# A change to a kernel

A Trainium2 kernel in raw Bass. Each change is traced through the code before it is run; then its result is given, and at the end why.

## The inputs

From the reference program:

~~~python
kernel_name = 'mk_adaln_d1_jaxref_r4_66d669'
~~~

The reference program's inputs, by name, type and shape:

~~~text
L0_attn_hidden_states: float32 [16, 512, 256]
L0_attn_Wq: float32 [256, 256]
L0_attn_bq: float32 [256]
L0_attn_Wk: float32 [256, 256]
L0_attn_bk: float32 [256]
L0_attn_Wv: float32 [256, 256]
L0_attn_bv: float32 [256]
L0_attn_dist_emb: float32 [511, 16]
L0_attn_Wo: float32 [256, 256]
L0_attn_bo: float32 [256]
L0_attn_ln_gamma: float32 [256]
L0_attn_ln_beta: float32 [256]
L0_ffn_w_router: float32 [8, 256]
L0_ffn_b_router: float32 [8]
L0_ffn_w_experts: float32 [8, 256, 256]
L0_ffn_b_experts: float32 [8, 256]
L0_c: float32 [16, 256]
L0_wmod: float32 [256, 1536]
~~~

## The kernel

This version passes the check below. Parts that the changes do not touch are left out, as marked.

~~~python
from contextlib import ExitStack
import concourse.bass as bass
from concourse import mybir
F32 = mybir.dt.float32
BF16 = mybir.dt.bfloat16
U32 = mybir.dt.uint32
ALU = mybir.AluOpType
ACT = mybir.ActivationFunctionType
P = 128
NB, S, E = 16, 512, 256
H = 16
D = E // H
M = 256
KC = E // P
TT = S // P
NE = 8
EPS_LN = 1e-5
EPS_ATTN = 1e-12
A_PARTS = (0, 1, 2, 0, 1, 0)
B_PARTS = (0, 0, 0, 1, 1, 2)
ROWS = len(A_PARTS) * D
D_B_PARTS = (0, 0, 1, 1, 0, 2)
COPIED = 2 * D
LOADED = ((0, 0, 2 * D), (4 * D, 2 * D, D), (5 * D, 0, D))
# ... lines 25 to 32 stand in the diff
WIN = 2 * TB
RPITCH = NT * TB * TB + 1024
SA, CA1, GAG, GAB, SB, CB1, GB_ = range(7)
NMOD = 7
def later(engine, semaphore, value):
    if isinstance(value, int) and value <= 0:
        return
    engine.wait_ge(semaphore, value)
def rows_of(parts):
    runs, at = [], 0
# ... lines 43 to 49 left out
A_RUNS, B_RUNS = rows_of(A_PARTS), rows_of(B_PARTS)
def modulation(nc, ins, mod_d, tab_d):
    ctx = ExitStack()
    with ctx:
        def sb(name, shape, dt=F32):
            return ctx.enter_context(nc.sbuf_tensor(name, shape, dt))
        def sem(name):
            return ctx.enter_context(nc.semaphore(name))
# ... lines 58 to 86 left out
        stored = sem("m_stored")
        with nc.Block() as block:
# ... lines 89 to 114 left out
            def _(dve):
                done = [0, 0]
                def then(instruction):
                    done[0] += 1
                    instruction.then_inc(step, 1)
                    dve.wait_ge(step, done[0])
                def then_t(instruction):
                    done[1] += 1
                    instruction.then_inc(t_step, 1)
                    dve.wait_ge(t_step, done[1])
# ... lines 125 to 135 left out
                nc.vector.tensor_tensor(parts[:, 2, :], res[:], parts[:, 1, :], ALU.subtract).then_inc(table_done, 1)
# ... lines 137 to 153 left out
def inverse_root(nc, then, y, v, root_of, s, t):
    root_of()
    then(nc.vector.reciprocal(y, s))
    then(nc.vector.tensor_tensor(t, y, y, ALU.mult))
# ... lines 158 to 170 stand in the diff
        wv = sb("a_wv", [P, KC, E])
# ... lines 172 to 177 stand in the diff
        mv = sb("a_mv", [P, 2, TT, 2])
        var = sb("a_var", [P, 2, TT])
        root = sb("a_root", [P, 2, TT])
        inv = sb("a_inv", [P, 2, TT])
        tmp = sb("a_tmp", [P, 2, TT])
# ... lines 183 to 197 stand in the diff
        root_out = sem("a_root_out")
        step = sem("a_step")
        xn_done = sem("a_xn_done")
        h_step = sem("a_h_step")
        h_done = sem("a_h_done")
        tr_done = sem("a_tr_done")
# ... lines 204 to 220 stand in the diff
                for i, name in enumerate(("wq", "wk")):
                    sp.dma_start(wqk[:, i], ins[name].rearrange("(k p) n -> p k n", p=P)).then_inc(w_loaded, 16)
# ... lines 223 to 251 stand in the diff
                    b = 2 * pair + u
                    later(pool, h_done, b - 1)
                    pool.dma_start(x[:, u], x_v[b]).then_inc(x_loaded[u], 16)
                    pool.dma_start(md[:, u], mod_d[b, SA:CA1 + 1, :].partition_broadcast(P)).then_inc(x_loaded[u], 16)
                load(0, 0)
                load(0, 1)
# ... lines 258 to 264 stand in the diff
                    later(pool, tr_done, b - 1)
                    later(pool, h_stored[u], 16 * pair)
# ... lines 267 to 269 left out
                    nc.gpsimd.tensor_tensor(h[:, u], h[:, u], md[:, u, 0:1, :].to_broadcast([P, TT, E]),
                                            ALU.add).then_inc(h_done, 1)
# ... lines 272 to 281 left out
            def _(pe):
                pe.wait_ge(ident_done, 1)
                pe.wait_ge(w_loaded, 96)
                def turn(pair, u):
                    b = 2 * pair + u
                    pe.wait_ge(h_done, b + 1)
                    later(pe, hT_done, b)
                    for t in range(TT):
                        for c in range(KC):
# ... lines 291 to 306 stand in the diff
                    for t in range(TT):
                        for k in range(KC):
# ... lines 309 to 327 stand in the diff
                def take_root(pair, u):
                    b = 2 * pair + u
                    act.wait_ge(root_in, b + 1)
                    nc.scalar.activation(root[:, u], var[:, u], ACT.Sqrt).then_inc(root_out, 1)
# ... lines 332 to 369 stand in the diff
                NSTEP = 7
                def normalise(pair, u):
# ... lines 372 to 390 left out
                    for t in range(TT):
                        last = nc.vector.tensor_scalar(xn[:, u, t, :], x[:, u, t, :], mv[:, u, t, 0:1],
# ... lines 393 to 427 stand in the diff
            return ctx.enter_context(nc.sbuf_tensor(name, shape, dt))
        def sem(name):
            return ctx.enter_context(nc.semaphore(name))
        UNIT = 1024
        QL = UNIT // TB
        KR = UNIT // TB
        NU = TB * TB // UNIT
        HU = NU // 2
# ... lines 436 to 450 stand in the diff
        k_units = sem("d_k_units")
        k_out = sem("d_k_out")
        q_added = sem("d_q_added")
        r_stored = [[sem(f"d_r_stored{u}_{p}") for p in range(NP)] for u in range(2)]
        NCOL = ng * NT
        NTILE = NCOL * NT
# ... lines 457 to 461 left out
        with nc.Block() as block:
            @block.gpsimd
            def _(pool):
                def load_win(col, base, lc):
                    later(pool, q_units, NU * (NT * (col - 1) + lc + 1))
                    pool.dma_start(win[lc][:], tab_d[:, bass.ds(base + lc * TB, WIN)]).then_inc(win_loaded[lc], 16)
# ... lines 468 to 482 stand in the diff
                    return S - TB - (col % NT) * TB
                for lc in range(NT):
                    load_win(0, base(0), lc)
                for u in range(2):
# ... lines 487 to 505 stand in the diff
                        load_win(col + 1, base(col + 1), lc)
# ... lines 507 to 520 stand in the diff
                    if n % HU == 0 and lc == 0:
                        pe.wait_ge(k_copied[u], col + 1)
                    if n == 0:
                        pe.wait_ge(win_loaded[lc], 16 * (col + 1))
# ... lines 525 to 531 stand in the diff
                    for lc in range(NT):
                        more = not (last and lc == NT - 1)
                        for n in range(NU + LEAD):
                            if n < NU:
                                q_unit(col, lc, n)
                            if n >= LEAD and more:
                                k_unit(col + (lc + 1) // NT, (lc + 1) % NT, n - LEAD)
                for n in range(NU):
                    k_unit(0, 0, n)
# ... lines 541 to 552 stand in the diff
                        act.wait_ge(k_units, NU * tile + n + 1)
                        if n == 0:
                            for p in range(NP):
# ... lines 556 to 570 stand in the diff
            def _(dve):
                def column(col, last=False):
                    for lc in range(NT):
                        tile = NT * col + lc
                        dve.wait_ge(k_out, NU * (tile + 1))
                        for n in range(NU):
                            dve.wait_ge(q_units, NU * tile + n + 1)
                            part = r[lc % 2][:, n * QL:(n + 1) * QL, :]
                            nc.vector.tensor_tensor(part, pq[n % 2][:], part, ALU.add).then_inc(q_added, 1)
                columns(dve, column)
            @block.sync
            def _(sp):
                def store(g, tile, u):
                    UP = NU // NP
                    for p in range(NP):
                        sp.wait_ge(q_added, NU * (g * NT * NT + tile) + UP * (p + 1))
                        part = TB // NP
                        to = r_d[g][tile // NT, :, bass.ds(tile % NT * TB * TB + p * part * TB, part * TB)]
                        sp.dma_start(to, r[u][:, p * part:(p + 1) * part, :].rearrange("n l r -> n (l r)")
                                     ).then_inc(r_stored[u][p], 16)
                for g in range(ng):
                    with sp.Fori(0, NT * NT // 2) as pair:
                        for u in range(2):
                            store(g, 2 * pair + u, u)
# ... lines 595 to 601 stand in the diff
            return ctx.enter_context(nc.sbuf_tensor(name, shape, dt))
        def ps(name, shape):
            return ctx.enter_context(nc.psum_tensor(name, shape, F32))
        def sem(name):
            return ctx.enter_context(nc.semaphore(name))
        GH = 4
        CT = P // GH
        U = 2 * GH
        RR = 4
        RING = 2
        SLOTS = 2 * H
        NH, NGR = nb * H, nb * H // GH
# ... lines 614 to 621 stand in the diff
        neg = sb("t_neg", [P, RING, TT, S])
        low = sb("t_low", [P, RING, TT])
        eT = sb("t_eT", [P, 2, GH, TT, TT, P])
        cs = sb("t_cs", [P, 2, S])
# ... lines 626 to 629 left out
        p_s = [ps(f"t_ps{i}", [P, S]) for i in range(2)]
# ... lines 631 to 634 left out
        ident_done = sem("t_ident_done")
# ... lines 636 to 665 left out
        with nc.Block() as block:
            @block.gpsimd
            def _(pool):
# ... lines 669 to 677 left out
                def copy_v(step, k):
                    G = 2 * step + k
# ... lines 680 to 700 left out
            def _(sp):
                def load_r(g, n, j):
                    later(sp, added, TT * (n - RR + 1))
                    for c in range(NT):
                        src = r_d[g][c, n - g * P, 0:NT * TB * TB].rearrange("(p x) -> p x", x=TT * TB)
                        sp.dma_start(r[:, j % RR, c].rearrange("p t r -> p (t r)"), src).then_inc(r_loaded[j % RR], 16)
                def load_v(b, k):
                    G = BG * b + k
# ... lines 709 to 712 left out
                def store(b, k):
                    sp.wait_ge(scaled, BG * b + k + 1)
                    for j in range(GH):
                        row = (GH * k + j) * D
                        sp.dma_start(cT_d[b, row:row + D, :], out[j * CT:j * CT + D, k % 2, :]
                                     ).then_inc(ctx_stored[k % 2], 16)
# ... lines 719 to 728 left out
                for g in range(NG):
                    first, last = g * GB // 2, (g + 1) * GB // 2 - 1
# ... lines 731 to 737 left out
                for k in range(BG - 3, BG):
                    store(nb - 1, k)
                for par in range(2):
                    sp.wait_ge(ctx_stored[par], STORE * NGR // 2)
            @block.tensor
            def _(pe):
# ... lines 744 to 751 stand in the diff
                        pe.wait_ge(pool_sub, 2 * n + t + 1)
                    else:
                        pe.wait_ge(act_sub, 2 * n + t - 1)
                    if t % 2 == 0:
                        later(pe, exped, 2 * n + t // 2 - 1)
                    for c in range(TT):
                        last = nc.tensor.transpose(p_t[t // 2][:, t % 2, c, :],
                                                   neg[:, j % RING, t, c * P:(c + 1) * P], ident[:])
                    last.then_inc(turned, 1)
# ... lines 761 to 783 left out
                def head(step, j):
                    n = U * step + j
                    fixed = isinstance(n, int)
                    for t in range(TT):
# ... lines 788 to 793 left out
                        G = 2 * step + k // GT - 1
                        if k % GT in (6, 10, 14) and (not fixed or 0 <= G < NGR):
                            weigh(G, (k // GT - 1) % 2, (k % GT - 6) // 4)
                        G = 2 * step + k // GT - 2
# ... lines 798 to 818 left out
            def _(dve):
# ... lines 820 to 838 left out
                def head(step, j):
                    n = U * step + j
                    fixed = isinstance(n, int)
                    for t in range(TT):
# ... lines 843 to 845 left out
                        G = 2 * step + k // GT - 2
# ... lines 847 to 852 left out
            def _(act):
                def subtract(n, j, t):
                    act.wait_ge(added, TT * n + t + 1)
                    nc.scalar.activation(neg[:, j % RING, t, :], neg[:, j % RING, t, :], ACT.Identity,
                                         bias=low[:, j % RING, t:t + 1], scale=-1.0).then_inc(act_sub, 1)
                def exp(n, j, half, G):
# ... lines 859 to 861 left out
                    to = eT[:, j // GH % 2, j % GH, :, 2 * half:2 * half + 2, :].rearrange("p c t q -> p t c q")
                    nc.scalar.activation(to, p_t[half][:], ACT.Exp, scale=(1.0 if half else -1.0)).then_inc(exped, 1)
                def empty(G, par):
                    act.wait_ge(weighed, TT * (G + 1))
                    later(act, scaled, G - 1)
                    nc.scalar.activation(cs[:, par, :], p_c[:], ACT.Copy).then_inc(emptied, 1)
                def head(step, j):
                    n = U * step + j
                    fixed = isinstance(n, int)
                    if not fixed or n < NH:
                        subtract(n, j, 2)
                    if not fixed or 1 <= n <= NH:
                        exp(n - 1, (j - 1) % U, 1, 2 * step + (j - 1) // GH)
                    if not fixed or n < NH:
                        subtract(n, j, 3)
# ... lines 877 to 889 stand in the diff
                        for j in range(U):
                            head(H // U * b + s, j)
                            piece, rest = divmod(U * s + j, 2)
                            if piece < len(pieces) and not rest and not last:
# ... lines 894 to 904 left out
def experts(nc, ins, mod_d, h_d, cT_d, out, nb=NB):
    ctx = ExitStack()
    with ctx:
        def sb(name, shape, dt=F32):
            return ctx.enter_context(nc.sbuf_tensor(name, shape, dt))
        def ps(name, shape):
            return ctx.enter_context(nc.psum_tensor(name, shape, F32))
        def sem(name):
            return ctx.enter_context(nc.semaphore(name))
        EP = NE // 2
        ident = sb("e_ident", [P, P])
# ... lines 916 to 942 left out
        at = sb("e_at", [P, TT, NE], U32)
        atf = sb("e_atf", [P, TT, NE])
        first = sb("e_first", [P, TT, NE])
# ... lines 946 to 958 left out
        ident_done = sem("e_ident_done")
# ... lines 960 to 1004 left out
        with nc.Block() as block:
# ... lines 1006 to 1071 left out
                def each(pair, u):
                    if not isinstance(pair, int) or 2 * pair + u + 2 < nb:
                        sums(pair + 1, u)
                    finish(pair, u)
# ... lines 1076 to 1082 left out
                def project(pair, u):
                    b = 2 * pair + u
                    pe.wait_ge(ctx_loaded[u], 16 * (pair + 1))
                    later(pe, bias_out, b)
                    for t in range(TT):
                        for k in range(KC):
                            last = nc.tensor.matmul(pA[:, t, :], cT[:, u, k, t * P:(t + 1) * P], wo[:, k, :],
                                                    start=(k == 0), stop=(k == KC - 1))
                    last.then_inc(attn_done, 1)
# ... lines 1092 to 1152 left out
                def each(pair, u):
                    body(pair, u)
# ... lines 1155 to 1159 left out
                def take_root(pair, u, i):
                    act.wait_ge(root_in, 2 * (2 * pair + u) + i + 1)
                    nc.scalar.activation(root[:], var[:], ACT.Sqrt).then_inc(root_out, 1)
                def empty(pair, u):
                    b = 2 * pair + u
                    act.wait_ge(h2_turned, b + 1)
                    later(act, x_unit, TT * EP * (b - 1))
                    nc.scalar.activation(h2T[:, u], pT[:], ACT.Copy).then_inc(h2T_out, 1)
# ... lines 1168 to 1201 left out
            def _(dve):
# ... lines 1203 to 1271 left out
                def combine(pair, u, t, first=0, last_n=NV):
# ... lines 1273 to 1276 left out
                    for n in range(first, last_n):
# ... lines 1278 to 1282 left out
                        nc.vector.scalar_tensor_tensor(even[:, u, t, :], pX[n][:, 0, :], m[:, 2 * n:2 * n + 1],
                                                       even[:, u, t, :], ALU.mult, ALU.add).then_inc(even_step, 1)
                        if n:
                            dve.wait_ge(odd_step, NV * tile + n)
                            nc.vector.scalar_tensor_tensor(odd[:, u, t, :], pX[n][:, 1, :], m[:, 2 * n + 1:2 * n + 2],
                                                           odd[:, u, t, :], ALU.mult, ALU.add).then_inc(odd_step, 1)
# ... lines 1289 to 1296 left out
                def each(pair, u):
                    nxt = (pair, 1) if u == 0 else (pair + 1, 0)
                    combine(pair, u, 0, 0, 2)
                    attn_norm(*nxt, lambda: combine(pair, u, 0, 2, NV))
                    combine(pair, u, 1)
                    x1_norm(*nxt)
                    combine(pair, u, 2)
                    combine(pair, u, 3, 0, 1)
                    route(*nxt)
                    combine(pair, u, 3, 1, NV)
                def after():
                    for t in range(TT):
                        combine(nb // 2 - 1, 1, t)
                batches(dve, before, each, after)
def program(nc, ins, out):
    def scratch(name, shape, dt=F32):
        return nc.dram_tensor(name, shape, dt, kind="Internal").ap()
    mod_d = scratch("mod_scratch", [NB, NMOD, E])
# ... lines 1315 to 1329 stand in the diff
    import concourse.bacc as bacc
    from concourse.bass_utils import run_bass_kernel_spmd
# ... lines 1332 to 1346 left out
    maps, ins = {}, {}
    for name, array in arrays.items():
        array = np.ascontiguousarray(array)
        maps["in_" + name] = array
        ins[name] = nc.dram_tensor("in_" + name, array.shape, mybir.dt.from_np(array.dtype), kind="ExternalInput").ap()
# ... lines 1352 to 1354 left out
~~~

## The check

Each version is built for the chip and then run in the instruction-level simulator with its race detector on. The run must end, and the outputs must be finite and agree with the reference within bounds. A version can fail by a data race, a semaphore race, a deadlock, NaN or inf, wrong values, a read of memory that it has not written, or a refusal by the build. The simulator fills memory that was never written with NaN and refuses most reads of bytes that still belong to an earlier tile. The race detector takes semaphore waits and drains, with what follows from them, as order. Queue order serves between TensorE's matmuls and transposes, except in the row-tile case below; on another engine it does not order a compute instruction's write after an earlier compute instruction's read, whatever the distance. It also counts as data races, when nothing orders them, two engines on one PSUM bank and 32-partition quadrant, reads included; two matmuls from different row tiles of one tiling mode into one bank and quadrant; and two Pool instructions in which different Q7 cores both read or both write the same 16 partitions, the cores being counted from each operand's start partition. A wait on an engine's compute instruction covers its earlier compute instructions. Most reads of SBUF or PSUM bytes last written under another tensor's name are refused, padding included.

## Change 1, to the kernel above

~~~diff
--- before.py
+++ after.py
@@ -25,8 +25,6 @@
 SD = 3 * D
 GB = P // H
 NG = NB // GB
-CW = 64
-NC = S // CW
 TB = 128
 NT = S // TB
 TAB = 2 * S
@@ -158,13 +156,13 @@
     then(nc.vector.tensor_tensor(t, t, v, ALU.mult))
     then(nc.vector.tensor_scalar(t, t, -0.5, 1.5, ALU.mult, ALU.add))
     then(nc.vector.tensor_tensor(y, y, t, ALU.mult))
-def projections(nc, ins, mod_d, h_d, qs_d, ks_d, qf_d, v_d, nb=NB):
+def projections(nc, ins, mod_d, h_d, n_d, rows_d, v_d, nb=NB):
     ctx = ExitStack()
     with ctx:
         def sb(name, shape, dt=F32):
             return ctx.enter_context(nc.sbuf_tensor(name, shape, dt))
-        def ps(name, shape):
-            return ctx.enter_context(nc.psum_tensor(name, shape, F32))
+        def ps(name, shape, dt=F32):
+            return ctx.enter_context(nc.psum_tensor(name, shape, dt))
         def sem(name):
             return ctx.enter_context(nc.semaphore(name))
         wqk = sb("a_wqk", [P, 2, KC, E])
@@ -172,6 +170,7 @@
         bqk = sb("a_bqk", [P, 2, KC])
         bv = sb("a_bv", [P, E])
         ident = sb("a_ident", [P, P])
+        identb = sb("a_identb", [P, P], BF16)
         x = sb("a_x", [P, 2, TT, E])
         md = sb("a_mod", [P, 2, 2, E])
         st = sb("a_stats", [P, 2, TT, 6])
@@ -183,15 +182,17 @@
         xn = sb("a_xn", [P, 2, TT, E])
         h = sb("a_h", [P, 2, TT, E])
         hT = sb("a_hT", [P, 2, KC, S])
-        q32 = sb("a_q32", [P, 2, KC, S])
         rest = sb("a_rest", [P, 2, KC, S])
         part = sb("a_part", [P, 2, 2, 3, KC, S], BF16)
         vs = sb("a_v", [P, 2, H, TT, D])
+        nat = sb("a_nat", [P, 2, SD, TT, P], BF16)
         pT = ps("a_pT", [P, KC, S])
-        pQ = ps("a_pQ", [P, 2, KC, S])
+        pQ = ps("a_pQ", [P, KC, S])
         pV = ps("a_pV", [P, TT, E])
+        pN = [ps(f"a_pN{i}", [P, TT, KC, P], BF16) for i in range(2)]
         w_loaded = sem("a_w_loaded")
         ident_zero = sem("a_ident_zero")
+        ident_step = sem("a_ident_step")
         ident_done = sem("a_ident_done")
         x_loaded = [sem(f"a_x_loaded{u}") for u in range(2)]
         root_in = sem("a_root_in")
@@ -204,17 +205,39 @@
         hT_done = sem("a_hT_done")
         qk_done = sem("a_qk_done")
         v_done = sem("a_v_done")
-        q32_done = sem("a_q32_done")
-        part0_done = sem("a_part0_done")
+        part_done = [sem(f"a_part_done{s}") for s in range(3)]
         rest_done = sem("a_rest_done")
-        part1_done = sem("a_part1_done")
-        part2_done = sem("a_part2_done")
         vs_done = sem("a_vs_done")
+        n_turned = sem("a_n_turned")
+        n_out_act = sem("a_n_out_act")
+        n_out_dve = sem("a_n_out_dve")
         h_stored = [sem(f"a_h_stored{u}") for u in range(2)]
-        q_stored = [sem(f"a_q_stored{u}") for u in range(2)]
+        rows_stored = [[sem(f"a_rows_stored{u}_{i}") for i in range(2)] for u in range(2)]
         v_stored = [sem(f"a_v_stored{u}") for u in range(2)]
+        n_stored = [[sem(f"a_n_stored{i}_{s}") for s in range(3)] for i in range(2)]
         x_v = ins["x"].rearrange("b (t p) e -> b p t e", p=P)
         h_v = h_d.rearrange("b (t p) e -> b p t e", p=P)
+        BY_DVE = (0, 2)
+        NA = 5
+        def n_out(b, i, s):
+            if (i, s) == BY_DVE:
+                return n_out_dve, b + 1
+            before = 3 * i + s
+            return n_out_act, NA * b + before + 1 - (1 if before > 2 else 0)
+        PG = GB // 2
+        def pairs(engine, each):
+            for u in range(2):
+                each(0, u, 0)
+            with engine.Fori(1, PG) as pair:
+                for u in range(2):
+                    each(pair, u, 0)
+            for u in range(2):
+                each(PG, u, 1)
+            with engine.Fori(PG + 1, nb // 2 - 1) as pair:
+                for u in range(2):
+                    each(pair, u, 1)
+            for u in range(2):
+                each(nb // 2 - 1, u, 1)
         with nc.Block() as block:
             @block.sync
             def _(sp):
@@ -223,29 +246,53 @@
                     sp.dma_start(bqk[:, i], ins["b" + name[1]]).then_inc(w_loaded, 16)
                 sp.dma_start(wv[:], ins["wv"].rearrange("(k p) n -> p k n", p=P)).then_inc(w_loaded, 16)
                 sp.dma_start(bv[:], ins["bv"].partition_broadcast(P)).then_inc(w_loaded, 16)
-                def store(pair, u):
-                    b = 2 * pair + u
-                    g, b8 = b // GB, b % GB
+                def store_nat(g, i):
+                    b = GB * g + GB - 1
+                    to = n_d[i][g].rearrange("r (p t) n -> p r (t n)", t=TT)
+                    for s in range(3):
+                        done, value = n_out(b, i, s)
+                        sp.wait_ge(done, value)
+                        sp.dma_start(to[:, s * D:(s + 1) * D, :],
+                                     nat[:, i, s * D:(s + 1) * D].rearrange("p r t n -> p r (t n)")
+                                     ).then_inc(n_stored[i][s], 16)
+                def store(pair, u, g):
+                    b = 2 * pair + u
                     sp.wait_ge(h_done, b + 1)
                     sp.dma_start(h_v[b], h[:, u]).then_inc(h_stored[u], 16)
+                    if g == 1 and isinstance(b, int) and b == GB:
+                        store_nat(0, 1)
                     sp.wait_ge(vs_done, b + 1)
                     sp.dma_start(v_d[b], vs[:, u].rearrange("p h t d -> p (h t d)")).then_inc(v_stored[u], 16)
-                    for i, dsts in enumerate((((qs_d, CW), (qf_d, S)), ((ks_d, CW),))):
-                        sp.wait_ge(part0_done, 2 * b + i + 1)
-                        sp.wait_ge(part1_done, 2 * b + i + 1)
-                        sp.wait_ge(part2_done, 2 * b + i + 1)
-                        for (dst, w), s, c in ((dw, s, c) for dw in dsts for s in range(3) for c in range(KC)):
-                                to = dst[g, :, b8, s * D + c * (D // KC):s * D + (c + 1) * (D // KC), :, :]
-                                sp.dma_start(to.rearrange("n d h w -> (d h) n w"),
-                                             part[:, u, i, s, c, :].rearrange("p (n w) -> p n w", w=w)
-                                             ).then_inc(q_stored[u], 16)
-                with sp.Fori(0, nb // 2) as pair:
+                    for i in range(2):
+                        for s in range(3):
+                            sp.wait_ge(part_done[s], 2 * b + i + 1)
+                        to = rows_d[i][b].rearrange("(c r) h w -> c (r h) w", c=3 * KC).rearrange("c p w -> p c w")
+                        sp.dma_start(to, part[:, u, i].rearrange("p s c w -> p (s c) w")).then_inc(rows_stored[u][i], 16)
+                def each(pair, u, g):
+                    store(pair, u, g)
+                for u in range(2):
+                    store(0, u, 0)
+                with sp.Fori(1, PG - 1) as pair:
                     for u in range(2):
-                        store(pair, u)
+                        store(pair, u, 0)
+                for u in range(2):
+                    store(PG - 1, u, 0)
+                store_nat(0, 0)
+                for u in range(2):
+                    store(PG, u, 1)
+                with sp.Fori(PG + 1, nb // 2) as pair:
+                    for u in range(2):
+                        store(pair, u, 1)
+                for i in range(2):
+                    store_nat(1, i)
                 for u in range(2):
                     sp.wait_ge(h_stored[u], 16 * (nb // 2))
                     sp.wait_ge(v_stored[u], 16 * (nb // 2))
-                    sp.wait_ge(q_stored[u], 16 * 18 * (nb // 2))
+                    for i in range(2):
+                        sp.wait_ge(rows_stored[u][i], 16 * (nb // 2))
+                for i in range(2):
+                    for s in range(3):
+                        sp.wait_ge(n_stored[i][s], 16 * NG)
             @block.gpsimd
             def _(pool):
                 def load(pair, u):
@@ -258,7 +305,9 @@
                 nc.gpsimd.memset(ident[:], 0.0).then_inc(ident_zero, 1)
                 pool.wait_ge(ident_zero, 1)
                 nc.gpsimd.affine_select(out=ident[:], in_=ident[:], compare_op=ALU.not_equal, fill=1.0,
-                                        base=0, pattern=[[-1, P]], channel_multiplier=1).then_inc(ident_done, 1)
+                                        base=0, pattern=[[-1, P]], channel_multiplier=1).then_inc(ident_step, 1)
+                pool.wait_ge(ident_step, 1)
+                nc.gpsimd.tensor_copy(identb[:], ident[:]).then_inc(ident_done, 1)
                 def modulate(pair, u):
                     b = 2 * pair + u
                     pool.wait_ge(xn_done, b + 1)
@@ -291,16 +340,16 @@
                             last = nc.tensor.transpose(pT[:, c, t * P:(t + 1) * P], h[:, u, t, c * P:(c + 1) * P],
                                                        ident[:])
                     last.then_inc(tr_done, 1)
-                def make_qk(pair, u):
-                    b = 2 * pair + u
-                    pe.wait_ge(hT_done, b + 1)
-                    for i in range(2):
-                        later(pe, q32_done, 2 * (b - 1) + i + 1)
-                        for c in range(KC):
-                            for k in range(KC):
-                                last = nc.tensor.matmul(pQ[:, i, c, :], wqk[:, i, k, c * P:(c + 1) * P],
-                                                        hT[:, u, k, :], start=(k == 0), stop=(k == KC - 1))
-                        last.then_inc(qk_done, 1)
+                def make_qk(pair, u, i):
+                    b = 2 * pair + u
+                    if i == 0:
+                        pe.wait_ge(hT_done, b + 1)
+                    later(pe, rest_done, 2 * b + i)
+                    for c in range(KC):
+                        for k in range(KC):
+                            last = nc.tensor.matmul(pQ[:, c, :], wqk[:, i, k, c * P:(c + 1) * P],
+                                                    hT[:, u, k, :], start=(k == 0), stop=(k == KC - 1))
+                    last.then_inc(qk_done, 1)
                 def make_v(pair, u):
                     b = 2 * pair + u
                     later(pe, vs_done, b)
@@ -309,19 +358,41 @@
                             last = nc.tensor.matmul(pV[:, t, :], hT[:, u, k, t * P:(t + 1) * P], wv[:, k, :],
                                                     start=(k == 0), stop=(k == KC - 1))
                     last.then_inc(v_done, 1)
-                def project(pair, u, more=True):
-                    make_qk(pair, u)
+                def turn_parts(pair, u, i):
+                    b = 2 * pair + u
+                    for s in range(3):
+                        pe.wait_ge(part_done[s], 2 * b + i + 1)
+                        j = 3 * i + s - 2
+                        out, value = n_out(b, j // 3, j % 3) if j >= 0 else n_out(b - 1, (j + 6) // 3, (j + 6) % 3)
+                        later(pe, out, value)
+                        for t in range(TT):
+                            for c in range(KC):
+                                src = part[:, u, i, s, c, :].rearrange("p (m t) -> p t m", t=TT)[:, t, :]
+                                last = nc.tensor.transpose(pN[(3 * i + s) % 2][:, t, c, :], src, identb[:])
+                        last.then_inc(n_turned, 1)
+                def project(pair, u, first=False, more=True):
+                    before = (pair, 0) if u == 1 else (pair - 1, 1)
+                    after = (pair, 1) if u == 0 else (pair + 1, 0)
+                    make_qk(pair, u, 0)
+                    if not first:
+                        turn_parts(*before, 1)
+                    make_v(pair, u)
+                    make_qk(pair, u, 1)
                     if more:
-                        turn(*((pair, 1) if u == 0 else (pair + 1, 0)))
-                    make_v(pair, u)
+                        turn(*after)
+                    turn_parts(pair, u, 0)
                 turn(0, 0)
                 for u in range(2):
-                    project(0, u)
+                    project(0, u, first=(u == 0))
                 with pe.Fori(1, nb // 2 - 1) as pair:
                     for u in range(2):
                         project(pair, u)
                 for u in range(2):
                     project(nb // 2 - 1, u, more=(u == 0))
+                turn_parts(nb // 2 - 1, 1, 1)
+            def empty_nat(nc_engine, i, s, b8, pN_of):
+                return nat[:, i, s * D:(s + 1) * D, :, bass.ds(b8 * H, H)].rearrange("p d t h -> p t d h"), \
+                    pN_of[:].rearrange("p t c (d h) -> p t (c d) h", h=H)
             @block.scalar
             def _(act):
                 act.wait_ge(w_loaded, 96)
@@ -332,38 +403,58 @@
                 def empty(pair, u):
                     b = 2 * pair + u
                     act.wait_ge(tr_done, b + 1)
-                    later(act, v_done, b - 1)
+                    later(act, qk_done, 2 * (b - 1))
                     nc.scalar.activation(hT[:, u], pT[:], ACT.Copy).then_inc(hT_done, 1)
-                def split(pair, u, more=True, more_roots=True):
-                    b = 2 * pair + u
-                    for i in range(2):
-                        act.wait_ge(qk_done, 2 * b + i + 1)
-                        later(act, rest_done, 2 * (b - 1) + i + 1)
-                        later(act, part0_done, 2 * (b - 1) + i + 1)
-                        for c in range(KC):
-                            last = nc.scalar.activation(q32[:, i, c, :], pQ[:, i, c, :], ACT.Identity,
-                                                        bias=bqk[:, i, c:c + 1])
-                        last.then_inc(q32_done, 1)
-                        act.wait_ge(q32_done, 2 * b + i + 1)
-                        later(act, q_stored[u], 16 * 18 * pair)
-                        nc.scalar.activation(part[:, u, i, 0], q32[:, i], ACT.Copy).then_inc(part0_done, 1)
+                def first_part(pair, u, i):
+                    b = 2 * pair + u
+                    act.wait_ge(qk_done, 2 * b + i + 1)
+                    later(act, rows_stored[u][i], 16 * pair)
+                    later(act, n_turned, 6 * (b - 2) + 3 * i + 3)
+                    for c in range(KC):
+                        last = nc.scalar.activation(part[:, u, i, 0, c, :], pQ[:, c, :], ACT.Identity,
+                                                    bias=bqk[:, i, c:c + 1])
+                    last.then_inc(part_done[0], 1)
+                def second_part(pair, u, i):
+                    b = 2 * pair + u
+                    act.wait_ge(rest_done, 2 * b + i + 1)
+                    nc.scalar.activation(part[:, u, i, 1], rest[:, i], ACT.Copy).then_inc(part_done[1], 1)
+                def empty_parts(pair, u, i, s, g):
+                    b = 2 * pair + u
+                    act.wait_ge(n_turned, 6 * b + 3 * i + s + 1)
+                    later(act, n_stored[i][s], 16 * g)
+                    to, src = empty_nat(act, i, s, b - GB * g, pN[(3 * i + s) % 2])
+                    nc.scalar.activation(to, src, ACT.Copy).then_inc(n_out_act, 1)
+                def each(pair, u, g, first=False, more=True, more_roots=True):
+                    before = (pair, 0) if u == 1 else (pair - 1, 1)
+                    after = (pair, 1) if u == 0 else (pair + 1, 0)
+                    late = 0 if isinstance(pair, int) and pair == PG and u == 0 else g
+                    first_part(pair, u, 0)
+                    if not first:
+                        empty_parts(*before, 1, 0, late)
+                        empty_parts(*before, 1, 1, late)
+                    second_part(pair, u, 0)
+                    if not first:
+                        empty_parts(*before, 1, 2, late)
+                    first_part(pair, u, 1)
                     if more:
-                        empty(*((pair, 1) if u == 0 else (pair + 1, 0)))
-                    for i in range(2):
-                        if i == 1 and more_roots:
-                            take_root(pair + 1, u)
-                        act.wait_ge(rest_done, 2 * b + i + 1)
-                        nc.scalar.activation(part[:, u, i, 1], rest[:, i], ACT.Copy).then_inc(part1_done, 1)
+                        empty(*after)
+                    empty_parts(pair, u, 0, 0, g)
+                    second_part(pair, u, 1)
+                    if more_roots:
+                        take_root(pair + 1, u)
+                    empty_parts(pair, u, 0, 1, g)
                 take_root(0, 0)
                 take_root(0, 1)
                 empty(0, 0)
-                for u in range(2):
-                    split(0, u)
-                with act.Fori(1, nb // 2 - 1) as pair:
-                    for u in range(2):
-                        split(pair, u)
-                for u in range(2):
-                    split(nb // 2 - 1, u, more=(u == 0), more_roots=False)
+                last_pair = nb // 2 - 1
+                def every(pair, u, g):
+                    fixed = isinstance(pair, int)
+                    each(pair, u, g, first=(fixed and pair == 0 and u == 0),
+                         more=not (fixed and pair == last_pair and u == 1),
+                         more_roots=not (fixed and pair == last_pair))
+                pairs(act, every)
+                for s in range(3):
+                    empty_parts(last_pair, 1, 1, s, 1)
             @block.vector
             def _(dve):
                 dve.wait_ge(w_loaded, 96)
@@ -393,35 +484,48 @@
                                                        inv[:, u, t:t + 1], ALU.subtract, ALU.mult)
                     last.then_inc(xn_done, 1)
                     assert count[0] == NSTEP
-                def split(pair, u, more=True):
-                    b = 2 * pair + u
-                    for i in range(2):
-                        dve.wait_ge(part0_done, 2 * b + i + 1)
-                        later(dve, part2_done, 2 * (b - 1) + i + 1)
-                        nc.vector.tensor_tensor(rest[:, i], q32[:, i], part[:, u, i, 0], ALU.subtract
-                                                ).then_inc(rest_done, 1)
-                    if more:
-                        normalise(pair + 1, u)
+                def take_rest(pair, u, i):
+                    b = 2 * pair + u
+                    dve.wait_ge(part_done[0], 2 * b + i + 1)
+                    later(dve, part_done[2], 2 * (b - 1) + i + 1)
+                    for c in range(KC):
+                        last = nc.vector.scalar_tensor_tensor(rest[:, i, c, :], pQ[:, c, :], bqk[:, i, c:c + 1],
+                                                              part[:, u, i, 0, c, :], ALU.add, ALU.subtract)
+                    last.then_inc(rest_done, 1)
+                def third_part(pair, u, i):
+                    b = 2 * pair + u
+                    dve.wait_ge(part_done[1], 2 * b + i + 1)
+                    nc.vector.tensor_tensor(part[:, u, i, 2], rest[:, i], part[:, u, i, 1], ALU.subtract
+                                            ).then_inc(part_done[2], 1)
+                def take_v(pair, u):
+                    b = 2 * pair + u
                     dve.wait_ge(v_done, b + 1)
                     later(dve, v_stored[u], 16 * pair)
                     for t in range(TT):
                         last = nc.vector.tensor_tensor(vs[:, u, :, t, :], pV[:, t, :].rearrange("p (h d) -> p h d", d=D),
                                                        bv[:].rearrange("p (h d) -> p h d", d=D), ALU.add)
                     last.then_inc(vs_done, 1)
-                    for i in range(2):
-                        dve.wait_ge(part1_done, 2 * b + i + 1)
-                        nc.vector.tensor_tensor(part[:, u, i, 2], rest[:, i], part[:, u, i, 1], ALU.subtract
-                                                ).then_inc(part2_done, 1)
+                def empty_parts(pair, u, g):
+                    b = 2 * pair + u
+                    i, s = BY_DVE
+                    dve.wait_ge(n_turned, 6 * b + 3 * i + s + 1)
+                    later(dve, n_stored[i][s], 16 * g)
+                    to, src = empty_nat(dve, i, s, b - GB * g, pN[(3 * i + s) % 2])
+                    nc.vector.tensor_copy(to, src).then_inc(n_out_dve, 1)
+                def each(pair, u, g):
+                    fixed = isinstance(pair, int)
+                    take_rest(pair, u, 0)
+                    third_part(pair, u, 0)
+                    take_v(pair, u)
+                    if not fixed or pair < nb // 2 - 1:
+                        normalise(pair + 1, u)
+                    take_rest(pair, u, 1)
+                    third_part(pair, u, 1)
+                    empty_parts(pair, u, g)
                 normalise(0, 0)
                 normalise(0, 1)
-                for u in range(2):
-                    split(0, u)
-                with dve.Fori(1, nb // 2 - 1) as pair:
-                    for u in range(2):
-                        split(pair, u)
-                for u in range(2):
-                    split(nb // 2 - 1, u, more=False)
-def distances(nc, tab_d, qs_d, ks_d, r_d, ng=NG):
+                pairs(dve, each)
+def distances(nc, tab_d, n_d, r_d, ng=NG):
     ctx = ExitStack()
     with ctx:
         def sb(name, shape, dt=F32):
@@ -436,15 +540,18 @@
         LEAD = 4
         NP = 8
         LOADS = 16 * len(LOADED)
-        q = [sb(f"d_q{u}", [ROWS, P, CW], BF16) for u in range(2)]
-        k = [sb(f"d_k{u}", [ROWS, P, CW], BF16) for u in range(2)]
+        NQ = 4
+        QW = TB // NQ
+        UQ = NU // NQ
+        q = [sb(f"d_q{c}", [ROWS, QW, P], BF16) for c in range(NQ)]
+        k = [sb(f"d_k{u}", [ROWS, TB // 2, P], BF16) for u in range(2)]
         win = [sb(f"d_win{i}", [ROWS, WIN], BF16) for i in range(NT)]
         r = [sb(f"d_r{u}", [P, TB, TB]) for u in range(2)]
         pq = [ctx.enter_context(nc.psum_tensor(f"d_pq{u}", [P, QL, TB], F32)) for u in range(2)]
         pk = [ctx.enter_context(nc.psum_tensor(f"d_pk{u}", [P, KR, TB], F32)) for u in range(2)]
-        q_loaded = [sem(f"d_q_loaded{u}") for u in range(2)]
+        q_loaded = [sem(f"d_q_loaded{c}") for c in range(NQ)]
         k_loaded = [sem(f"d_k_loaded{u}") for u in range(2)]
-        q_copied = [sem(f"d_q_copied{u}") for u in range(2)]
+        q_copied = [sem(f"d_q_copied{c}") for c in range(NQ)]
         k_copied = [sem(f"d_k_copied{u}") for u in range(2)]
         win_loaded = [sem(f"d_win_loaded{i}") for i in range(NT)]
         q_units = sem("d_q_units")
@@ -468,15 +575,16 @@
                 def load_k(col, u):
                     later(pool, k_units, NU * (NT * col - 1) + HU * (u + 1))
                     for row, stored, rows in LOADED:
-                        pool.dma_start(k[u][row:row + rows, :, :].rearrange("r (b h) w -> r b (h w)", b=GB),
-                                       ks_d[col // NT, (col % NT) * 2 + u][:, stored:stored + rows, :, :]
-                                       .rearrange("b r h w -> r b (h w)")).then_inc(k_loaded[u], 16)
+                        at = col % NT * TB + u * TB // 2
+                        pool.dma_start(k[u][row:row + rows, :, :].rearrange("r l n -> r (l n)"),
+                                       n_d[1][col // NT, stored:stored + rows, at:at + TB // 2, :]
+                                       .rearrange("r l n -> r (l n)")).then_inc(k_loaded[u], 16)
                 def copy(x, loaded, uses, copied):
                     pool.wait_ge(loaded, LOADS * uses)
-                    nc.gpsimd.tensor_copy(x[COPIED:2 * COPIED].rearrange("r n w -> r (n w)").bitcast(F32),
-                                          x[0:COPIED].rearrange("r n w -> r (n w)").bitcast(F32)).then_inc(copied, 1)
-                def copy_q(tile, u):
-                    copy(q[u], q_loaded[u], tile + 1, q_copied[u])
+                    nc.gpsimd.tensor_copy(x[COPIED:2 * COPIED].rearrange("r l n -> r (l n)").bitcast(F32),
+                                          x[0:COPIED].rearrange("r l n -> r (l n)").bitcast(F32)).then_inc(copied, 1)
+                def copy_q(tile, c):
+                    copy(q[c], q_loaded[c], tile + 1, q_copied[c])
                 def copy_k(col, u):
                     copy(k[u], k_loaded[u], col + 1, k_copied[u])
                 def base(col):
@@ -487,19 +595,22 @@
                     load_k(0, u)
                 for u in range(2):
                     copy_k(0, u)
-                copy_q(0, 0)
+                for c in range(NQ // 2):
+                    copy_q(0, c)
                 for tile in range(NTILE):
                     col, lc = tile // NT, tile % NT
                     more = col + 1 < NCOL
                     if lc == NT - 1 and more:
                         copy_k(col + 1, 0)
-                    copy_q(tile, 1)
+                    copy_q(tile, 2)
+                    copy_q(tile, 3)
                     if lc == NT - 1 and more:
                         copy_k(col + 1, 1)
                     if lc == NT - 2 and more:
                         load_k(col + 1, 0)
                     if tile + 1 < NTILE:
                         copy_q(tile + 1, 0)
+                        copy_q(tile + 1, 1)
                     if lc == NT - 2 and more:
                         load_k(col + 1, 1)
                     if more:
@@ -507,14 +618,14 @@
             @block.tensor
             def _(pe):
                 def q_unit(col, lc, n):
-                    u, tile = n // HU, NT * col + lc
-                    if n % HU == 0:
-                        pe.wait_ge(q_copied[u], tile + 1)
+                    c, tile = n // UQ, NT * col + lc
+                    if n % UQ == 0:
+                        pe.wait_ge(q_copied[c], tile + 1)
                     later(pe, q_added, NU * tile + n - 1)
                     for a in range(QL):
                         l = n * QL + a
                         rhs = bass.AP(win[lc], l + TB - 1, [[WIN, ROWS], [-1, TB]])
-                        last = nc.tensor.matmul(pq[n % 2][:, a, :], q[u][:, :, l % CW], rhs, start=True, stop=True)
+                        last = nc.tensor.matmul(pq[n % 2][:, a, :], q[c][:, l % QW, :], rhs, start=True, stop=True)
                     last.then_inc(q_units, 1)
                 def k_unit(col, lc, n):
                     u, tile = n // HU, NT * col + lc
@@ -525,7 +636,7 @@
                     later(pe, k_out, NU * tile + n - 1)
                     for a in range(KR):
                         c = n * KR + a
-                        last = nc.tensor.matmul(pk[n % 2][:, a, :], k[u][:, :, c % CW],
+                        last = nc.tensor.matmul(pk[n % 2][:, a, :], k[u][:, c % (TB // 2), :],
                                                 win[lc][:, TB - 1 - c:2 * TB - 1 - c], start=True, stop=True)
                     last.then_inc(k_units, 1)
                 def column(col, last=False):
@@ -541,12 +652,13 @@
                 columns(pe, column)
             @block.scalar
             def _(act):
-                def load_q(col, lc, u):
-                    later(act, q_units, NU * (NT * col + lc - 1) + HU * (u + 1))
+                def load_q(col, lc, c):
+                    later(act, q_units, NU * (NT * col + lc - 1) + UQ * (c + 1))
                     for row, stored, rows in LOADED:
-                        act.dma_start(q[u][row:row + rows, :, :].rearrange("r (b h) w -> r b (h w)", b=GB),
-                                      qs_d[col // NT, 2 * lc + u][:, stored:stored + rows, :, :]
-                                      .rearrange("b r h w -> r b (h w)")).then_inc(q_loaded[u], 16)
+                        at = lc * TB + c * QW
+                        act.dma_start(q[c][row:row + rows, :, :].rearrange("r l n -> r (l n)"),
+                                      n_d[0][col // NT, stored:stored + rows, at:at + QW, :]
+                                      .rearrange("r l n -> r (l n)")).then_inc(q_loaded[c], 16)
                 def fill(col, lc):
                     tile = NT * col + lc
                     for n in range(NU):
@@ -556,15 +668,15 @@
                                 later(act, r_stored[lc % 2][p], 16 * (NT // 2 * col + lc // 2))
                         nc.scalar.activation(r[lc % 2][:, :, n * KR:(n + 1) * KR], pk[n % 2][:].rearrange("p r l -> p l r"),
                                              ACT.Copy).then_inc(k_out, 1)
-                        if n % HU == HU - 1 - LEAD % HU and not (isinstance(tile, int) and tile == 0):
-                            load_q(col, lc, n // HU)
+                        if n % UQ == 0 and not (isinstance(tile, int) and tile == 0):
+                            load_q(col, lc, n // UQ)
                 def column(col, last=False):
                     for lc in range(1, NT):
                         fill(col, lc)
                     if not last:
                         fill(col + 1, 0)
-                for u in range(2):
-                    load_q(0, 0, u)
+                for c in range(NQ):
+                    load_q(0, 0, c)
                 fill(0, 0)
                 columns(act, column)
             @block.vector
@@ -595,7 +707,7 @@
                 for u in range(2):
                     for p in range(NP):
                         sp.wait_ge(r_stored[u][p], 16 * NTILE // 2)
-def attention(nc, qf_d, ks_d, v_d, r_d, cT_d, nb=NB):
+def attention(nc, rows_d, v_d, r_d, cT_d, nb=NB):
     ctx = ExitStack()
     with ctx:
         def sb(name, shape, dt=F32):
@@ -614,8 +726,8 @@
         BG = H // GH
         GT = GH * TT
         ident = sb("t_ident", [P, P])
-        qa = sb("t_qa", [ROWS, 1, SLOTS, S], BF16)
-        kb = sb("t_kb", [ROWS, NC, SLOTS, CW], BF16)
+        qa = sb("t_qa", [ROWS, SLOTS, S], BF16)
+        kb = sb("t_kb", [ROWS, SLOTS, S], BF16)
         vv = sb("t_v", [P, 2, GH, TT, D])
         vx = sb("t_vx", [P, 2, GH, TT, 2, D])
         r = sb("t_r", [P, RR, NT, TT, TB])
@@ -744,8 +856,8 @@
                 pe.wait_ge(ident_done, 1)
                 def score(n, j, t):
                     later(pe, added, TT * n + t - 1)
-                    lhs = qa[:, 0, n % SLOTS, :].rearrange("r (p t) -> r t p", t=TT)[:, t, :]
-                    nc.tensor.matmul(p_s[t % 2][:], lhs, kb[:, :, n % SLOTS, :],
+                    lhs = qa[:, n % SLOTS, :].rearrange("r (p t) -> r t p", t=TT)[:, t, :]
+                    nc.tensor.matmul(p_s[t % 2][:], lhs, kb[:, n % SLOTS, :],
                                      start=True, stop=True).then_inc(scored, 1)
                 def turn(n, j, t):
                     if t < 2:
@@ -877,13 +989,12 @@
                         exp(n, j, 0, 2 * step + j // GH)
                     if j % GH == GH - 1 and (not fixed or 7 <= n):
                         empty(2 * step + j // GH - 1, (j // GH - 1) % 2)
-                pieces = [(qa, qf_d, run) for run in A_RUNS] + [(kb, ks_d, run) for run in B_RUNS]
+                pieces = [(qa, rows_d[0], run) for run in A_RUNS] + [(kb, rows_d[1], run) for run in B_RUNS]
                 def load(b, piece):
                     u = b % 2
-                    g, b8 = b // GB, b % GB
                     tensor, src, (row, stored, rows) = pieces[piece]
-                    act.dma_start(tensor[row:row + rows, :, bass.ds(u * H, H), :].rearrange("r n h w -> r n (h w)"),
-                                  src[g, :, b8, stored:stored + rows, :, :].rearrange("n r h w -> r n (h w)")
+                    act.dma_start(tensor[row:row + rows, bass.ds(u * H, H), :].rearrange("r h w -> r (h w)"),
+                                  src[b, stored:stored + rows, :, :].rearrange("r h w -> r (h w)")
                                   ).then_inc(batch_loaded, 16)
                 def batch(b, last=False):
                     for s in range(H // U):
@@ -1315,15 +1426,14 @@
     tab_d = scratch("table_scratch", [ROWS, TAB], BF16)
     h_d = scratch("h_scratch", [NB, S, E])
     v_d = scratch("v_scratch", [NB, P, H, TT, D])
-    qs_d = scratch("q_chunks_scratch", [NG, NC, GB, SD, H, CW], BF16)
-    ks_d = scratch("k_chunks_scratch", [NG, NC, GB, SD, H, CW], BF16)
-    qf_d = scratch("q_rows_scratch", [NG, 1, GB, SD, H, S], BF16)
+    n_d = [scratch(f"{x}_by_place_scratch", [NG, SD, S, P], BF16) for x in "qk"]
+    rows_d = [scratch(f"{x}_rows_scratch", [NB, SD, H, S], BF16) for x in "qk"]
     cT_d = scratch("ctx_scratch", [NB, E, S])
     r_d = [scratch(f"r{g}_scratch", [NT, P, RPITCH]) for g in range(NG)]
     modulation(nc, ins, mod_d, tab_d)
-    projections(nc, ins, mod_d, h_d, qs_d, ks_d, qf_d, v_d)
-    distances(nc, tab_d, qs_d, ks_d, r_d)
-    attention(nc, qf_d, ks_d, v_d, r_d, cT_d)
+    projections(nc, ins, mod_d, h_d, n_d, rows_d, v_d)
+    distances(nc, tab_d, n_d, r_d)
+    attention(nc, rows_d, v_d, r_d, cT_d)
     experts(nc, ins, mod_d, h_d, cT_d, out)
 def kernel(**inputs):
     import numpy as np
~~~

### Trace

1. The diff in order.
- Constants: `CW` and `NC` go.
- `projections` buffers: `identb`, `nat` and `pN[2]` (bf16 PSUM) added; `q32` removed; `pQ` halved to [P, KC, S].
- Semaphores: `part_done[3]`, `n_turned`, `n_out_act`, `n_out_dve`, `rows_stored`, `n_stored`, `ident_step` added.
- Loop helper `pairs`, splitting batches at `PG` = 4.
- SP: `store` writes rows by one DMA per q/k, and `store_nat` writes `n_d` once per group.
- Pool: a copy to `identb`.
- PE: `make_qk` per i, `turn_parts`, and a new order in `project`.
- ACT: `first_part`, `second_part`, `empty_parts`, a new `each`.
- DVE: `take_rest`, `third_part`, `take_v`, `empty_parts`, a new `each`.
- `distances`: q in four quarters [96, 32, 128], k in two halves [96, 64, 128].
- `attention`: `qa` and `kb` as [96, 32, 512], one DMA per piece.
- `program`: new scratches and calls.

2. Space. PSUM: `pT`, `pQ` and `pV` take 4 KiB each, two banks apiece. Each `pN` is 4·2·128·2 = 2048 bytes, one bank. That makes 8 banks, which is all of them. SBUF: `nat` is 2·48·4·128·2 = 98304 bytes, `part` 24576, six buffers of 8192, and weights plus small buffers about 12 KiB. The sum is near 180 KiB against about 208 KiB usable, so it fits.

3. Is the bf16 transpose legal and correct in PSUM? `nc.tensor.transpose(pN[...][:, t, c, :], src, identb[:])` has bf16 data, identity and output. The Trainium skill's PSUM page says a transpose of 2-byte elements writes pairs as 4-byte words, which is right for unit step and even runs at a 4-byte start. Each output is 128 contiguous elements at a multiple of 256 bytes, so every pair is aligned. `identb` is written before `ident_done`, and PE waits for that.

4. Does the layout agree? `src` takes position m·4+t, and its output partition is m. `nat[m, i, s*D+(c d), t, b8*16+h]` goes to `"r (p t) n -> p r (t n)"`, so S = p·4+t matches. `distances` reads n = b8·16+h, the same order as the old (b h). Rows: `"(c r) h w -> c (r h) w"` with c = 6 and r = 8 gives partition d·16+h of chunk (s c), as before.

5. `n_out` counts. ACT order per batch is (0,0), (0,1), then in the next `each` (1,0), (1,1), (1,2). The values are 5b+1, 5b+2, 5b+3, 5b+4, 5b+5. `before + 1 - 1` for (1,0) gives 5b+3, which agrees. DVE takes (0,2) at b+1. PE's slot reuse two turns back: for 3i+s = 0, j = -2 maps to (b-1, 1, 1), which used `pN[0]`. At b = 0 the value is -1 and is skipped.

6. `hT` reuse: `later(act, qk_done, 2 * (b - 1))` replaces the wait on v. In `project`, `make_v(b-2)` precedes `make_qk(b-2, 1)`. TensorE matmuls complete in program order, so count 2(b-1) covers both readers. The removed v wait is thereby replaced.

7. `pQ` reuse: PE waits for `rest_done` at 2b+i. DVE's `take_rest` reads `pQ` only after `part_done[0]` reaches 2b+i+1, by which time ACT's read is over. The two readers are ordered on the bank, and PE follows both. `scalar_tensor_tensor` has just one PSUM tensor input.

8. `part` and `rest` reuse: `first_part` waits for `rows_stored[u][i]` at 16·pair and `n_turned` at 6(b-2)+3i+3. The second and third parts follow that through `rest_done` and `part_done[1]`. `rest[:, i]` waits for `part_done[2]` at 2(b-1)+i+1, which itself followed `second_part(b-1, i)`. Ordered.

9. Group change at b = 8. SP runs `store_nat(0, 0)` after batch 7, and `store_nat(0, 1)` inside `store(4, 0, 1)` after the h store. ACT's `each(4, 0, 1)` empties batch 7's (1, s) with `late` = 0, so column 7·16. Then (0, 0) of batch 8 waits for `n_stored[0][0]` at 16, given by the earlier store. No circular need appears there.

10. Are the roots still served in time? ACT previously waited only for rests before `take_root`, and DVE issued both rests before `normalise(pair + 1, u)`. The new DVE `each(0, 0, 0)` runs `take_rest(0,0,0)`, `third_part(0,0,0)`, `take_v(0,0)`, `normalise(1, 0)`, `take_rest(0,0,1)`. The new ACT order ends `first_part(0,0,1)`, `empty(0,1)`, `empty_parts(0,0,0,0,0)`, `second_part(0,0,1)`, `take_root(1, 0)`, `empty_parts(0,0,0,1,0)`.

11. Run the counts. ACT's prologue supplies roots only for batches 0 and 1, so `root_out` = 2. DVE reaches `normalise(1, 0)`, batch 2. Its `xn` needs `inv`, which `inverse_root` forms with `reciprocal(y, s)` from the root. The root is written solely by `take_root(1, 0)`, making `root_out` 3. Lines 372 to 390 are left out, so the wait itself is unseen. Yet a version that passes with the race detector must order that read after ACT's write, and `root_out` is incremented for nothing else.

12. ACT reaches `take_root(1, 0)` only past `act.wait_ge(rest_done, 2 * b + i + 1)` in `second_part(0,0,1)`, that is `rest_done` ≥ 2. DVE has given 1, from `take_rest(0,0,0)`. The second increment belongs to `take_rest(0,0,1)`, which sits behind `normalise(1, 0)` on the same queue. DVE waits for ACT's root and ACT waits for DVE's rest.

13. Could another engine break the cycle? Only `take_rest` increments `rest_done`, and only `take_root` increments `root_out`. ScalarE and VectorE queues are strict FIFO, so neither can step over. The cycle stands in the first batch on every schedule.

14. Remaining places. In `distances`, `q[c]` is refilled after `q_units` reaches UQ·(c+1) of the prior tile. The `load_q` threshold and `copy_q` counts are consistent with four quarters, and `win` is untouched. In `attention`, `qa[:, n % SLOTS, :]` and `kb` keep the same shapes per head. Nothing there comes earlier.

15. Weighing. Layouts, banks and reuse waits close. The certain fault is the order of `normalise(pair + 1, u)` before `take_rest(pair, u, 1)` on DVE, against `second_part(pair, u, 1)` before `take_root(pair + 1, u)` on ACT. The forecast is a deadlock in batch 0 of `projections`.

Verdict before the run: it deadlocks (chance of passing: 4 in 100).

### Result

The version deadlocked.

~~~text
DeadlockException: Deadlock detected!
simulate(): machine quiescent with 37 timeline(s) still parked — deadlock:
  core 0 I-1118: parked on SemWait { wait: SyncWait { sync_type: semaphore, id: 129, ant_name: Some("a_rest_done"), wait_mode: sem_ge_imm, wait_value: Some(2), wait_reg: None }, receive_overhead_ns: 8 }
  core 0 I-158: parked on SemWait { wait: SyncWait { sync_type: semaphore, id: 127, ant_name: Some("a_part_done1"), wait_mode: sem_ge_imm, wait_value: Some(2), wait_reg: None }, receive_overhead_ns: 0 }
  core 0 I-1796: parked on SemWait { wait: SyncWait { sync_type: semaphore, id: 117, ant_name: Some("a_root_out"), wait_mode: sem_ge_imm, wait_value: Some(3), wait_reg: None }, receive_overhead_ns: 7 }
[cut]
~~~

## Trying a fix

Steps 10 to 12 found this fault: I-1796 is DVE wanting `a_root_out` 3, while ACT wants `a_rest_done` 2 before giving it. I-1118 is that ACT wait or PE's identical `make_qk(0, 1, 0)` wait. I-158 is SP awaiting `a_part_done1` 2. The message is cut.

~~~diff
--- before.py
+++ after.py
@@ -518,7 +518,7 @@
                     third_part(pair, u, 0)
                     take_v(pair, u)
+                    take_rest(pair, u, 1)
                     if not fixed or pair < nb // 2 - 1:
                         normalise(pair + 1, u)
-                    take_rest(pair, u, 1)
                     third_part(pair, u, 1)
                     empty_parts(pair, u, g)
~~~

`take_rest(pair, u, 1)` needs only `first_part(pair, u, 1)`, which waits on nothing from the next `normalise`. It now raises `rest_done` first, so ACT passes `second_part` and reaches `take_root`. No count, buffer or semaphore changes, and the order again matches the old `split`. The later waits, including those at batch 8 and in `distances`, close when recounted. The remaining risk is a left-out line or a second fault in code that the deadlock kept from running. Chance of passing: 85 in 100.

The patched version passed the check.

The pass confirms that the cycle is gone, in the simulator; the patched version was not run on a chip. The patch cures the fault, but `normalise` for batch b + 2 now stands behind DVE's wait on `part_done[0]` for the second rest. `take_root` ahead of `second_part(pair, u, 1)` is another place. "needs only `first_part`" is false: `take_rest` also waits on `part_done[2]`. "again matches the old `split`" holds for both rests before `normalise`, but not for the whole order: `third_part(pair, u, 0)` and `take_v` stay ahead of it.

## Why change 1 failed

The rule is that an in-order engine must not place the work that another engine waits for behind its own wait for that engine's later item. It comes from the code's waits and from the strict FIFO queues that the Trainium skill's PSUM page gives ScalarE and VectorE, so a chip would hang too (not run). Two orders protected these lines before: DVE took both rests before `normalise`, and ACT took the root before waiting for the second rest.

The trace in hindsight. The verdict before the run was right. Steps 10 to 13 decided it. Step 10 is false in "ACT previously waited only for rests before `take_root`": the old `split` also waited there for `qk_done`, and through `empty` for `tr_done`; of the current batch's rests it waited for the first alone before the root. Step 14 is loose in saying that `kb` keeps its shape per head: the slice was [96, 8, 64] and is now [96, 512], with the same elements in the same order. Step 11 rested on a left-out line for DVE's wait on `root_out`; the message settles it with the value 3. The trace named no second fault. The pass of the patched version supports the layout, bank and reuse steps 2 to 9 within the simulator.

To carry over. When a change reorders work on two in-order engines that feed each other, list what each must issue before every wait and run the counts from the first batch on, checking that no producer stands behind a wait for an item that the other engine issues only after its wait for that producer.
